# A change to a kernel

A Trainium2 kernel in raw Bass. Each change is traced through the code before it is run; then its result is given, and at the end why.

## The kernel

This version passes the check below. Parts that the changes do not touch are left out, as marked.

~~~python
from contextlib import ExitStack
import numpy as np
import concourse.bass as bass
from concourse import mybir
F32 = mybir.dt.float32
F32R = mybir.dt.float32r
BF16 = mybir.dt.bfloat16
I32 = mybir.dt.int32
ALU = mybir.AluOpType
ACT = mybir.ActivationFunctionType
AXX = mybir.AxisListType.X
P = 128
# ... lines 13 to 19 stand in the diff
class Turn:
    def __init__(self, value, least=None):
        self.value = value
        self.fixed = least is None
# ... lines 24 to 29 stand in the diff
    least = turn.least * per + more
    if turn.fixed and least <= 0:
        return
    assert least > 0
    eng.wait_ge(sem, turn.count(per, more))
class Chain:
    def __init__(self, eng, sem, per):
        self.eng, self.sem, self.per = eng, sem, per
    def begin(self, turn, done=0):
        self.turn, self.n = turn, done
    def link(self, instruction):
        self.n += 1
        instruction.then_inc(self.sem, 1)
        wait(self.eng, self.sem, self.turn, self.per, self.n)
    def end(self):
        assert self.n == self.per, (self.n, self.per)
def build(nc, x_in, w_qkva, gamma_in, router_in, w0_in, w1_in, wo_in, out):
    G, S, D = x_in.shape
    E, _, H = w0_in.shape
    CAP = (2 * S // E + 3) // 4 * 4
    KD = D // P
    TILES = S // P
    HT = TILES // 2
    T = HT * P
    NCH = 3 * D // P
    HC = -(-H // P)
    HLAST = H - (HC - 1) * P
    ROW = D + 4
    GT1, GT2, EX1, TOK = D, D + 1, D + 2, D + 3
    ESLOTS = G * CAP
    NSLOT = E * ESLOTS
# ... lines 61 to 63 left out
    WCOL = 2 * KD * P + D
    STAGES = 4
# ... lines 66 to 68 left out
    slots = nc.dram_tensor("slots", [NSLOT + 2 * S, ROW], F32, kind="Internal").ap()
    sums = nc.dram_tensor("sums", [NTOK + T, D], F32, kind="Internal").ap()
    with ExitStack() as ctx:
        def sb(name, shape, dt=F32):
            return ctx.enter_context(nc.sbuf_tensor(name, shape, dt))
        def sem(name):
            return ctx.enter_context(nc.semaphore(name))
# ... lines 76 to 84 stand in the diff
        wTlo = sb("wTlo", [P, KD, 3 * D], F32R)
        sig = sb("sig", [P, KD, T])
        y = sb("y", [P, 2, KD, T])
        z = sb("z", [P, 2, KD, T])
        x2nT = sb("x2nT", [P, KD, T])
        fill = sb("fill", [P, FJ, ROW])
        whi = sb("whi", [P, HC, WCOL], F32R)
        wlo = sb("wlo", [P, HC, WCOL], F32R)
        stage = sb("stage", [P, STAGES, WCOL])
        hhi = sb("hhi", [P, 3, T], F32R)
        hlo = sb("hlo", [P, 3, T], F32R)
        ident = sb("ident", [P, P])
        before = sb("before", [P, P], BF16)
# ... lines 98 to 105 left out
        tokid = sb("tokid", [P, TILES])
# ... lines 107 to 120 left out
        mx = sb("mx", [P, TILES])
        dl = sb("dl", [P, TILES, E])
# ... lines 123 to 125 left out
        raw = sb("raw", [P, TILES, E])
        eq = sb("eq", [P, TILES, E])
        gate = sb("gate", [P, 2, TILES])
        top = sb("top", [P, 2, TILES])
        mask = sb("mask", [P, 2, TILES, E], BF16)
        cnt1 = sb("cnt1", [P, E])
        pos = sb("pos", [P, 2, TILES, E])
# ... lines 133 to 142 stand in the diff
        hf = y[:, 0]
        bank = [ctx.enter_context(nc.psum_tensor(f"bank{i}", [P, 512], F32)) for i in range(8)]
        tA = bank[0:2]
        pa, pkv, pq = bank[2], bank[3], bank[4]
        tC = bank[5:7]
        lg = bank[7][:, 0:TILES * E]
        cum = bank[7][:, 128:128 + 2 * TILES * E]
        tot = bank[7][:, 384:384 + E]
        up = [bank[2:4], bank[5:7]]
        yb = [bank[4], bank[7]]
        x_loaded = [sem(f"x_loaded{h}") for h in range(2)]
        consts_loaded = sem("consts_loaded")
        wq_loaded = sem("wq_loaded")
        consts_made = sem("consts_made")
# ... lines 157 to 168 left out
        place_chain = sem("place_chain")
# ... lines 170 to 176 left out
        split_lo = sem("split_lo")
        a_done = sem("a_done")
        kv_done = sem("kv_done")
        q_done = sem("q_done")
        sig_done = sem("sig_done")
        scan_done = sem("scan_done")
        z_done = sem("z_done")
        back = sem("back")
        x1_done = sem("x1_done")
        stats2 = sem("stats2")
# ... lines 187 to 193 stand in the diff
        logits = sem("logits")
        shifted = sem("shifted")
        exps = sem("exps")
        masks = sem("masks")
        counted = sem("counted")
        routed = sem("routed")
        scattered = sem("scattered")
        scatter_done = sem("scatter_done")
        w_staged = [sem(f"w_staged{i}") for i in range(STAGES)]
        w_hi0 = sem("w_hi0")
        w_split0 = sem("w_split0")
# ... lines 205 to 221 left out
        apart = {eng: sem(f"apart{i}") for i, eng in enumerate((nc.sync, nc.vector, nc.gpsimd))}
        out_stored = sem("out_stored")
        block = ctx.enter_context(nc.Block())
        def stand_apart(eng):
            eng.sem_inc(apart[eng], 1)
        def xslot(g, h, j, n=1):
# ... lines 228 to 238 stand in the diff
        def experts(eng, fn):
            with eng.Fori(0, E - 1) as e:
                fn(Turn(e, 0), False)
            fn(Turn(E - 1), True)
        def weight_loads(sync, e, hc):
            n = P if hc < HC - 1 else HLAST
            c = slice(hc * P, hc * P + n)
            s = hc % STAGES
            ev = e.value
            for k, w in enumerate((w0_in, w1_in)):
                src = w[bass.ds(ev, 1), :, c].rearrange("o (k p) h -> p (o k) h", p=P)
                dst = stage[:, s, k * KD * P:(k + 1) * KD * P].rearrange("p (k h) -> p k h", k=KD)[:, :, 0:n]
                sync.dma_start(dst, src).then_inc(w_staged[s], 16)
# ... lines 252 to 257 stand in the diff
        def chunk_before(hc):
            return hc - STAGES if hc >= STAGES else max(c for c in range(HC) if c % STAGES == hc) - HC
        @block.sync
        def _(sync):
            def wait_apart(signal, turn, per, more):
                wait(sync, signal, turn, per, more)
                if not turn.fixed:
# ... lines 265 to 268 left out
            def load_x(g, h):
                if not g.fixed or g.value >= XSLOTS:
                    wait_apart(x1_stored[h], g, 16, -16 * (XSLOTS - 1))
                    wait_apart(norm2, g, 2, -2 * XSLOTS + h + 1)
# ... lines 273 to 286 left out
            sync.dma_start(wraw, w_qkva.rearrange("(c p) d -> p c d", p=P)).then_inc(wq_loaded, 16)
# ... lines 288 to 296 left out
            sync.dma_start(sums[NTOK:NTOK + T, :].rearrange("(p j) c -> p j c", p=P),
                           fill[:, :, 0:D]).then_inc(sums_tail, 16)
            for n in range(E * FT):
                sync.dma_start(slots[n * T:(n + 1) * T, :].rearrange("(p j) c -> p j c", p=P),
                               fill[:, :, :]).then_inc(prefilled, 16)
                if n == FT:
                    load_x(Turn(2), 0)
                    load_x(Turn(2), 1)
            def step(i):
                for h in range(2):
                    if not i.fixed or i.value < G + 1:
# ... lines 308 to 317 stand in the diff
                step(Turn(i))
            def load_rows(e, t):
                wait_apart(rows_free, e, FT, t + 1)
                sync.wait_ge(scatter_done, 2 * (t + 1) + FREE_SCATTER)
                src = slots[0:NSLOT, :].rearrange("(e s) c -> e s c", e=E)[bass.ds(e.value, 1), t * T:(t + 1) * T, :]
# ... lines 323 to 327 left out
            sync.wait_ge(norm2, 2 * (last_there + 1))
            load_rows(Turn(0), 0)
            sync.wait_ge(w_split0, HC)
            def expert(e, last):
                for t in range(FT):
                    if t < FT - 1:
                        load_rows(e, t + 1)
                    elif not last:
                        load_rows(e.plus(1), 0)
                        for hc in range(HC):
                            wait_apart(w_split, e, HC, HC + chunk_before(hc) + 1)
# ... lines 339 to 347 left out
        def _(pool):
            pool.sem_inc(scatter_done, FREE_SCATTER)
            pool.sem_inc(rows_free, FREE_ROWS)
            pool.memset(ident[:, :], 0.0).then_inc(consts_raw, 1)
# ... lines 352 to 361 left out
            pool.iota(fill[:, :, TOK].bitcast(I32), pattern=[[1, FJ]], base=NTOK,
                      channel_multiplier=FJ).then_inc(fill_made, 1)
            pool.iota(rank[:, :], pattern=[[-1, E]], base=E, channel_multiplier=0,
                      allow_small_or_imprecise_dtypes=True)
            pool.iota(dump[:, :], pattern=[[P, 2 * TILES]], base=NSLOT, channel_multiplier=1,
                      allow_small_or_imprecise_dtypes=True)
            pool.iota(tokid[:, :], pattern=[[P, TILES]], base=0, channel_multiplier=1,
# ... lines 369 to 381 stand in the diff
                pool.tensor_tensor(pw1[:, h, 1, :], ve1[:, h, 1, :], phalf[:, :], ALU.pow).then_inc(pow1, 1)
            def powers2(g, h):
                wait(pool, stats2, g, 2, h + 1)
                pool.tensor_tensor(sc2[:, h, :], ve2[:, h, :], nhalf[:, :], ALU.pow).then_inc(pow2, 1)
            def scatter(g, k, a, b):
# ... lines 387 to 417 stand in the diff
                pool.wait_ge(x1_stored[h], 16 * G)
            def expert(e, last):
                for t in range(FT):
                    wait(pool, y_read, e, FT * FJ, FJ * (t + 1) + FJ)
                    stand_apart(pool)
                    for j in range(FJ):
                        idx = rows2[:, t % 2, j, TOK:TOK + 1].bitcast(I32)
                        pool.indirect_dma_start(sums[:, :], bass.IndirectOffsetOnAxis(idx, 0),
                                                ysb[:, t % 2, j, :], None, compute_op=ALU.add).then_inc(added, 16)
# ... lines 427 to 430 left out
        def _(act):
            act.sem_inc(y_read, FJ)
            act.wait_ge(consts_loaded, 32)
            def sigmoid(g, h, ch):
                wait(act, a_done, g, 4, 2 * h + ch + 1)
                act.activation(sig[:, ch, :], pa[:, :], ACT.Sigmoid).then_inc(sig_done, 1)
            def normalise1(g, h):
                wait(act, fac1, g, 2, h + 1)
                wait(act, t1, g, 2, h)
                for j in range(HT):
                    last = act.activation(xn[:, j, :], xslot(g, h, j), ACT.Identity,
                                          bias=nb1[:, h, j:j + 1], scale=sc1[:, h, j:j + 1])
                last.then_inc(norm1, 1)
            def split1(g, h):
                wait(act, t1, g, 2, h + 1)
                for k in range(KD):
                    act.activation(xThi[:, h, k, :], tA[k][:, :], ACT.Copy, scale=gamma[:, k:k + 1]).then_inc(split_hi, 1)
# ... lines 448 to 463 stand in the diff
                for k in range(KD):
                    act.activation(x2nT[:, k, :], tC[k][:, :], ACT.Copy).then_inc(x2nT_done, 1)
            def exponent(g):
                wait(act, shifted, g, 1, 1)
                act.activation(ex[:, :, :], dl[:, :, :], ACT.Exp).then_inc(exps, 1)
            act.wait_ge(wq_t, 1)
# ... lines 470 to 503 stand in the diff
                    wait(act, ft, e, KD * FT, KD * t + k + 1)
                    act.activation(xThi[:, t % 2, k, :], tA[k][:, :], ACT.Copy).then_inc(fx_hi, 1)
            prepare(Turn(0), 0)
            for h in range(2):
                act.wait_ge(x1_stored[h], 16 * G)
            def next_weights(e, hc):
                staged(act, e.plus(1), hc)
                wait(act, down, e, HC * FT, HC * (FT - 1) + hc + 1 + FREE_DOWN)
                act.activation(whi[:, hc, :], stage[:, hc % STAGES, :], ACT.Copy).then_inc(w_hi, 1)
            def expert(e, last):
                for t in range(FT):
                    fetch = t == FT - 1 and not last
                    for hc in range(HC):
# ... lines 517 to 524 left out
                        act.activation(hhi[0:n, hc % 3, :], hf[0:n, hc % 2, :], ACT.Copy).then_inc(h_hi, 1)
# ... lines 526 to 540 left out
        def _(dve):
# ... lines 542 to 548 left out
            in_choose = Chain(dve, choose_chain, 14)
            in_place = Chain(dve, place_chain, 9)
            in_gate = Chain(dve, gate_chain, FT + 1)
            def statistics1(g, h):
                wait(dve, x_loaded[h], g, 16, 16)
                stand_apart(dve)
                in_stats1.begin(g, 2 * h)
                for j in range(HT):
                    last = dve.bn_stats(st1[:, h, j, :], xslot(g, h, j))
                in_stats1.link(last)
                stand_apart(dve)
                for j in range(HT):
                    last = dve.bn_aggr(mv1[:, h, j, :], st1[:, h, j, :])
                in_stats1.link(last)
                dve.tensor_scalar(ve1[:, h, 0, :], mv1[:, h, :, 1], LN_EPS, None, ALU.add)
                dve.tensor_scalar(ve1[:, h, 1, :], mv1[:, h, :, 1], float(D), None, ALU.mult).then_inc(stats1, 1)
            def factors1(g, h):
                wait(dve, pow1, g, 2, h + 1)
                in_fac1.begin(g, 4 * h)
                in_fac1.link(dve.tensor_tensor(nrm[:, :], pw1[:, h, 0, :], pw1[:, h, 1, :], ALU.mult))
                in_fac1.link(dve.tensor_scalar(rec[:, :], nrm[:, :], NORM_MIN, None, ALU.max))
                in_fac1.link(dve.reciprocal(rec[:, :], rec[:, :]))
                in_fac1.link(dve.scalar_tensor_tensor(out=sc1[:, h, :], in0=pw1[:, h, 0, :], scalar=float(D) ** 0.5,
                                                      in1=rec[:, :], op0=ALU.mult, op1=ALU.mult))
                dve.scalar_tensor_tensor(out=nb1[:, h, :], in0=mv1[:, h, :, 0], scalar=-1.0, in1=sc1[:, h, :],
                                         op0=ALU.mult, op1=ALU.mult).then_inc(fac1, 1)
            def split1(g, h):
                for k in range(KD):
                    wait(dve, split_hi, g, 4, 2 * h + k + 1)
                    dve.scalar_tensor_tensor(out=xTlo[:, h, k, :], in0=tA[k][:, :], scalar=gamma[:, k:k + 1],
                                             in1=xThi[:, h, k, :].bitcast(F32), op0=ALU.mult,
                                             op1=ALU.subtract).then_inc(split_lo, 1)
            def recurrence(g, h, ch):
                n = 2 * h + ch + 1
                wait(dve, sig_done, g, 4, n)
                wait(dve, kv_done, g, 4, n)
                dve.tensor_tensor_scan(y[:, h, ch, :], sig[:, ch, :], pkv[:, :],
                                       0.0 if h == 0 else y[:, 0, ch, T - 1:T], ALU.mult, ALU.add).then_inc(scan_done, 1)
                wait(dve, scan_done, g, 4, n)
                wait(dve, q_done, g, 4, n)
                wait(dve, back, g, 2, h - 1)
                dve.tensor_tensor(z[:, h, ch, :], pq[:, :], y[:, h, ch, :], ALU.mult).then_inc(z_done, 1)
            def residual(g, h):
                wait(dve, back, g, 2, h + 1)
                for m in range(HT // 2):
                    at = xslot(g, h, 2 * m, 2)
                    last = dve.tensor_tensor(at, at, tC[m][:, :], ALU.add)
                last.then_inc(x1_done, 1)
                wait(dve, x1_done, g, 2, h + 1)
                stand_apart(dve)
                in_stats2.begin(g, 2 * h)
                for j in range(HT):
                    last = dve.bn_stats(st2[:, h, j, :], xslot(g, h, j))
                in_stats2.link(last)
                stand_apart(dve)
                for j in range(HT):
                    last = dve.bn_aggr(mv2[:, h, j, :], st2[:, h, j, :])
                in_stats2.link(last)
                dve.tensor_scalar(ve2[:, h, :], mv2[:, h, :, 1], LN_EPS, None, ALU.add).then_inc(stats2, 1)
            def factors2(g, h):
                wait(dve, pow2, g, 2, h + 1)
                dve.scalar_tensor_tensor(out=nb2[:, h, :], in0=mv2[:, h, :, 0], scalar=-1.0, in1=sc2[:, h, :],
                                         op0=ALU.mult, op1=ALU.mult).then_inc(fac2, 1)
            def over_experts(ap):
                return ap.unsqueeze(2).to_broadcast([P, TILES, E])
# ... lines 614 to 626 stand in the diff
                for k in range(2):
                    p = raw if k == 0 else ex
                    link(dve.reduce_max(gate[:, k, :], p[:, :, :], AXX))
                    link(dve.tensor_tensor(eq[:, :, :], p[:, :, :], over_experts(gate[:, k, :]), ALU.is_equal))
                    link(dve.tensor_tensor(dl[:, :, :], eq[:, :, :], ranks, ALU.mult))
                    link(dve.reduce_max(top[:, k, :], dl[:, :, :], AXX))
                    ins = dve.tensor_tensor(mask[:, k, :, :], dl[:, :, :], over_experts(top[:, k, :]), ALU.is_equal)
                    if k == 0:
                        link(ins)
                        link(dve.scalar_tensor_tensor(
                            out=ex[:, :, :].rearrange("p t e -> p (t e)"),
                            in0=mask[:, 0, :, :].rearrange("p t e -> p (t e)"), scalar=0.0,
                            in1=raw[:, :, :].rearrange("p t e -> p (t e)"), op0=ALU.is_equal, op1=ALU.mult))
                    else:
                        ins.then_inc(masks, 1)
                in_choose.end()
            def place(g):
                wait(dve, counted, g, 1, 1)
                in_place.begin(g)
                link = in_place.link
                link(dve.tensor_scalar(cnt1[:, :], tot, float(CAP), None, ALU.min))
                dve.tensor_tensor(pos[:, 0, :, :], cum4[:, 0], mask[:, 0, :, :], ALU.mult)
                link(dve.tensor_tensor(pos[:, 1, :, :], cum4[:, 1],
                                       cnt1[:, :].unsqueeze(1).to_broadcast([P, TILES, E]), ALU.add))
# ... lines 651 to 658 stand in the diff
                                              op0=ALU.mult, op1=ALU.add))
                link(dve.scalar_tensor_tensor(out=slotf2, in0=slotf2, scalar=slotbase[:, :], in1=dump[:, :],
# ... lines 661 to 671 stand in the diff
                in_place.end()
            for k in range(KD):
                for m, (a, b) in enumerate(((0, 512), (512, NCH * P))):
                    dve.wait_ge(wq_hi, 2 * k + m + 1)
# ... lines 676 to 712 stand in the diff
                wait(dve, rows_loaded[p], e, 16 * FT // 2, 16 * (t // 2 + 1))
                dve.scalar_tensor_tensor(out=gsel[:, 0, :], in0=rows2[:, p, :, EX1], scalar=expert_no[:, :],
                                         in1=rows2[:, p, :, GT1], op0=ALU.is_equal, op1=ALU.mult)
                in_gate.begin(e, t)
                in_gate.link(dve.scalar_tensor_tensor(out=gsel[:, 1, :], in0=rows2[:, p, :, EX1],
                                                      scalar=expert_no[:, :], in1=rows2[:, p, :, GT2],
                                                      op0=ALU.not_equal, op1=ALU.mult))
                dve.tensor_tensor(gslot[:, p, :], gsel[:, 0, :], gsel[:, 1, :], ALU.add).then_inc(gate_done, 1)
                for k in range(KD):
                    wait(dve, fx_hi, e, KD * FT, KD * t + k + 1)
                    dve.tensor_tensor(xTlo[:, p, k, :], tA[k][:, :], xThi[:, p, k, :].bitcast(F32),
                                      ALU.subtract).then_inc(fx_lo, 1)
            prepare(Turn(0), 0)
            def next_weights(e, hc):
                wait(dve, w_hi, e, HC, hc + 1)
                dve.tensor_tensor(wlo[:, hc, :], stage[:, hc % STAGES, :], whi[:, hc, :].bitcast(F32),
                                  ALU.subtract).then_inc(w_split, 1)
            def expert(e, last):
                for t in range(FT):
                    fetch = t == FT - 1 and not last
                    for hc in range(HC):
# ... lines 734 to 737 left out
                        dve.tensor_tensor(hf[0:n, hc % 2, :], up[hc % 2][1][0:n, :], gel[0:n, hc % 2, :],
                                          ALU.mult).then_inc(mul_done, 1)
                        wait(dve, h_hi, e, HC * FT, c + 1)
                        dve.tensor_tensor(hlo[0:n, hc % 3, :], hf[0:n, hc % 2, :], hhi[0:n, hc % 3, :].bitcast(F32),
                                          ALU.subtract).then_inc(h_lo, 1)
# ... lines 743 to 755 left out
        def _(pe):
# ... lines 757 to 759 left out
            PARTS = ((0, 0), (0, 1), (1, 0))
            def projection(g, h, ch):
# ... lines 762 to 771 stand in the diff
                            last = pe.matmul(dst[:, :], (wThi, wTlo)[wp][:, k, cols], (xThi, xTlo)[xp][:, h, k, :],
                                             start=m == 0 and k == 0, stop=m == 2 and k == KD - 1)
                    last.then_inc(done, 1)
            def transpose1(g, h):
                wait(pe, norm1, g, 2, h + 1)
                wait(pe, split_lo, g, 4, 2 * h)
                for j in range(HT):
                    for k in range(KD):
                        last = pe.transpose(tA[k][:, j * P:(j + 1) * P], xn[:, j, k * P:(k + 1) * P], ident[:, :])
                last.then_inc(t1, 1)
            def transpose_back(g, h):
                wait(pe, z_done, g, 4, 2 * h + 2)
                if h == 0:
                    wait(pe, x2nT_done, g, 4, 0)
                else:
                    wait(pe, x1_done, g, 2, 1)
                for j in range(HT):
                    for k in range(KD):
                        at = (j % 2) * D + k * P
                        last = pe.transpose(tC[j // 2][:, at:at + P], z[:, h, k, j * P:(j + 1) * P], ident[:, :])
                last.then_inc(back, 1)
            def transpose2(g, h):
                wait(pe, norm2, g, 2, h + 1)
                if h == 0:
                    wait(pe, x1_done, g, 2, 2)
                else:
# ... lines 798 to 804 stand in the diff
                if h == 0:
                    wait(pe, shifted, g, 1, 0)
                for j in range(HT):
                    for k in range(KD):
                        at = (h * HT + j) * E
                        last = pe.matmul(lg[:, at:at + E], x2nT[:, k, j * P:(j + 1) * P], router[:, k, :],
                                         start=k == 0, stop=k == KD - 1)
                last.then_inc(logits, 1)
            def count(g):
                wait(pe, masks, g, 1, 1)
                cum4 = cum.rearrange("p (k t e) -> p k t e", k=2, e=E)
                for t in range(TILES):
                    pe.matmul(cum4[:, :, t, :], before[:, :], mask[:, :, t, :], start=True, stop=t == 0)
                    for u in range(t):
                        pe.matmul(cum4[:, :, t, :], ones[:, :], mask[:, :, u, :], start=False, stop=u == t - 1)
                for t in range(TILES):
                    last = pe.matmul(tot, ones[:, :], mask[:, 0, t, :], start=t == 0, stop=t == TILES - 1)
                last.then_inc(counted, 1)
            pe.wait_ge(wq_loaded, 16)
            for k in range(KD):
                for c in range(NCH):
                    last = pe.transpose(bank[2 * k + c // 4][:, (c % 4) * P:(c % 4 + 1) * P],
                                        wraw[:, c, k * P:(k + 1) * P], ident[:, :])
            last.then_inc(wq_t, 1)
# ... lines 829 to 858 stand in the diff
                wait(pe, rows_loaded[p], e, 16 * FT // 2, 16 * (t // 2 + 1))
                for k in range(KD):
                    for j in range(FJ):
                        last = pe.transpose(tA[k][:, j * P:(j + 1) * P], rows2[:, p, j, k * P:(k + 1) * P], ident[:, :])
                    last.then_inc(ft, 1)
            prepare(Turn(0), 0)
            pe.wait_ge(w_split0, HC)
            pe.wait_ge(z_done, 4 * G)
            pe.wait_ge(x2nT_done, 4 * G)
            def up_chunk(e, t, hc):
# ... lines 869 to 876 left out
                for w, done in ((0, up0), (1, up1)):
                    for m, (wp, xp) in enumerate(PARTS):
                        for k in range(KD):
                            at = (w * KD + k) * P
                            last = pe.matmul(up[hc % 2][w][0:n, :], (whi, wlo)[wp][:, hc, at:at + n],
                                             (xThi, xTlo)[xp][:, t % 2, k, :],
                                             start=m == 0 and k == 0, stop=m == 2 and k == KD - 1)
                    last.then_inc(done, 1)
            def down_chunk(e, t, hc):
                n = P if hc < HC - 1 else HLAST
                wait(pe, h_lo, e, HC * FT, HC * t + hc + 1)
                if hc == 0:
                    wait(pe, y_read, e, FT * FJ, FJ * t + FJ)
                    pe.wait_ge(routed, G)
                for j in range(FJ):
                    for m, (wp, xp) in enumerate(PARTS):
                        last = pe.matmul(yb[j // 2][:, (j % 2) * D:(j % 2 + 1) * D],
                                         (hhi, hlo)[xp][0:n, hc % 3, j * P:(j + 1) * P],
                                         (whi, wlo)[wp][0:n, hc, 2 * KD * P:WCOL],
# ... lines 896 to 927 left out
~~~

## The check

Each version is built for the chip and then run in the instruction-level simulator with its race detector on. The run must end, and the outputs must be finite and agree with the reference within bounds. A version can fail by a data race, a semaphore race, a deadlock, NaN or inf, wrong values, a read of memory that it has not written, or a refusal by the build. The simulator fills memory that was never written with NaN and refuses most reads of bytes that still belong to an earlier tile. The race detector takes semaphore waits and drains, with what follows from them, as order. Queue order serves between TensorE's matmuls and transposes, except in the row-tile case below; on another engine it does not order a compute instruction's write after an earlier compute instruction's read, whatever the distance. It also counts as data races, when nothing orders them, two engines on one PSUM bank and 32-partition quadrant, reads included; two matmuls from different row tiles of one tiling mode into one bank and quadrant; and two Pool instructions in which different Q7 cores both read or both write the same 16 partitions, the cores being counted from each operand's start partition. A wait on an engine's compute instruction covers its earlier compute instructions. Most reads of SBUF or PSUM bytes last written under another tensor's name are refused, padding included.

## Change 1, to the kernel above

~~~diff
--- before.py
+++ after.py
@@ -13,7 +13,7 @@
 PREPARE = 6
 LN_EPS = 1e-5
 NORM_MIN = 1e-12
-FREE_SCATTER = 1
+FREE_SCATTER = 2
 FREE_MUL = 2
 FREE_DOWN = 3
 FREE_ROWS = 2
@@ -24,6 +24,9 @@
         self.least = value if least is None else least
     def plus(self, n):
         return Turn(self.value + n, None if self.fixed else self.least + n)
+    @property
+    def parity(self):
+        return self.least % 2
     def count(self, per, more):
         return self.value * per + more
 def wait(eng, sem, turn, per, more):
@@ -76,9 +79,8 @@
         ROWS2 = 2 * FJ * ROW
         xring = sb("xring", [P, 2 * XG + ROWS2])
         assert ROWS2 >= XG
-        rows = sb("rows", [P, TILES, ROW])
+        rows = sb("rows", [P, 2, TILES, ROW])
         xn = sb("xn", [P, HT, D])
-        x2n = sb("x2n", [P, 2, HT, D])
         xThi = sb("xThi", [P, 2, KD, T], F32R)
         xTlo = sb("xTlo", [P, 2, KD, T], F32R)
         wThi = sb("wThi", [P, KD, 3 * D], F32R)
@@ -133,10 +135,10 @@
         psel = sb("psel", [P, 2, TILES])
         keep = sb("keep", [P, 2, TILES])
         slotf = sb("slotf", [P, 2, TILES])
-        sloti = sb("sloti", [P, 2, TILES], I32)
+        sloti = sb("sloti", [P, 2, 2, TILES], I32)
         gsel = sb("gsel", [P, 2, FJ])
         gslot = sb("gslot", [P, 2, FJ])
-        wraw = x2n[:, :, :, :].rearrange("p a b c -> p (a b c)")[:, 0:NCH * D].rearrange("p (c d) -> p c d", c=NCH)
+        wraw = rows[:, 0].rearrange("p j c -> p (j c)")[:, 0:NCH * D].rearrange("p (c d) -> p c d", c=NCH)
         rows2 = xring[:, 2 * XG:2 * XG + ROWS2].rearrange("p (b j c) -> p b j c", b=2, j=FJ)
         ysb = xring[:, 0:2 * FJ * D].rearrange("p (b j c) -> p b j c", b=2, j=FJ)
         gel = sig
@@ -187,7 +189,6 @@
         pow2 = sem("pow2")
         fac2 = sem("fac2")
         norm2 = sem("norm2")
-        rows_x = sem("rows_x")
         x1_stored = [sem(f"x1_stored{h}") for h in range(2)]
         t2 = sem("t2")
         x2nT_done = sem("x2nT_done")
@@ -228,11 +229,12 @@
             at = (g.value % XSLOTS) * XG + (h * HT + j) * D
             return xring[:, bass.ds(at, n * D)]
         def pipeline(eng, stage_fn):
-            for i in range(-1, 2):
+            for i in range(-2, 2):
                 stage_fn(Turn(i))
-            with eng.Fori(2, G - 1) as i:
+            with eng.Fori(2, G - 2, 2) as i:
                 stage_fn(Turn(i, 2))
-            for i in range(G - 1, G + 2):
+                stage_fn(Turn(i + 1, 3))
+            for i in range(G - 2, G + 2):
                 stage_fn(Turn(i))
         def live(i, ahead):
             return True if not i.fixed else 0 <= i.value + ahead < G
@@ -252,6 +254,7 @@
             sync.dma_start(stage[0:n, s, 2 * KD * P:WCOL],
                            wo_in[bass.ds(ev, 1), c, :].rearrange("o h m -> h (o m)")).then_inc(w_staged[s], 16)
         per_stage = [len(range(s, HC, STAGES)) for s in range(STAGES)]
+        first_chunks = {-1: range(0, 2), 0: range(2, 6), 1: range(6, HC)}
         def staged(eng, e, hc):
             s = hc % STAGES
             wait(eng, w_staged[s], e, 48 * per_stage[s], 48 * (hc // STAGES + 1))
@@ -308,10 +311,13 @@
                         store_x1(i.plus(-1), h)
                     if not i.fixed or i.value + 2 < G:
                         load_x(i.plus(2), h)
+            def first_weights(a, b):
+                for hc in range(a, b):
+                    sync.wait_ge(w_split0, chunk_before(hc) + 1)
+                    weight_loads(sync, Turn(0), hc)
+            first_weights(STAGES, 2 * STAGES)
             step(Turn(1))
-            for hc in range(STAGES, HC):
-                sync.wait_ge(w_split0, chunk_before(hc) + 1)
-                weight_loads(sync, Turn(0), hc)
+            first_weights(2 * STAGES, HC)
             with sync.Fori(2, G - 2) as i:
                 step(Turn(i, 2))
             for i in range(G - 2, G + 1):
@@ -369,13 +375,10 @@
                       allow_small_or_imprecise_dtypes=True)
             pool.memset(slotbase[:, :], float(E * ESLOTS))
             pool.memset(expert_no[:, :], 0.0).then_inc(consts_made, 1)
-            def first_weights(a, b):
-                for hc in range(a, b):
-                    staged(pool, Turn(0), hc)
-                    pool.tensor_copy(whi[:, hc, :], stage[:, hc % STAGES, :]).then_inc(w_hi0, 1)
-                    pool.wait_ge(w_hi0, hc + 1)
-                    pool.tensor_tensor(wlo[:, hc, :], stage[:, hc % STAGES, :], whi[:, hc, :].bitcast(F32),
-                                       ALU.subtract).then_inc(w_split0, 1)
+            def first_weights(hc):
+                pool.wait_ge(w_hi0, hc + 1)
+                pool.tensor_tensor(wlo[:, hc, :], stage[:, hc % STAGES, :], whi[:, hc, :].bitcast(F32),
+                                   ALU.subtract).then_inc(w_split0, 1)
             def powers1(g, h):
                 wait(pool, stats1, g, 2, h + 1)
                 pool.tensor_tensor(pw1[:, h, 0, :], ve1[:, h, 0, :], nhalf[:, :], ALU.pow)
@@ -387,31 +390,34 @@
                 if k == 0 and a == 0:
                     pool.wait_ge(prefilled, 16 * E * FT)
                     wait(pool, routed, g, 1, 1)
-                    wait(pool, rows_x, g, 1, 1)
+                    wait(pool, norm2, g, 2, 2)
                 for t in range(a, b):
-                    pool.indirect_dma_start(slots[:, :], bass.IndirectOffsetOnAxis(sloti[:, k, t:t + 1], 0),
-                                            rows[:, t, :], None).then_inc(scattered, 16)
+                    pool.indirect_dma_start(slots[:, :], bass.IndirectOffsetOnAxis(sloti[:, g.parity, k, t:t + 1], 0),
+                                            rows[:, g.parity, t, :], None).then_inc(scattered, 16)
                 if k == 1 and b == TILES:
                     wait(pool, scattered, g, 16 * 2 * TILES, 16 * 2 * TILES)
                     pool.sem_inc(scatter_done, 1)
             def step(i):
-                A, C, Dg = live(i, 1), live(i, -1), live(i, -2)
-                if A:
-                    powers1(i.plus(1), 0)
-                if C:
-                    powers2(i.plus(-1), 0)
+                S, B, Dg = live(i, 2), live(i, 0), live(i, -2)
+                first = first_chunks.get(i.value, ()) if i.fixed else ()
+                if S:
+                    powers1(i.plus(2), 0)
+                for hc in first[0:len(first) // 2]:
+                    first_weights(hc)
                 if Dg:
-                    scatter(i.plus(-2), 0, 0, TILES // 2)
-                if C:
-                    powers2(i.plus(-1), 1)
+                    scatter(i.plus(-2), 0, 0, TILES)
+                if S:
+                    powers1(i.plus(2), 1)
+                for hc in first[len(first) // 2:]:
+                    first_weights(hc)
+                if B:
+                    powers2(i, 0)
                 if Dg:
-                    scatter(i.plus(-2), 0, TILES // 2, TILES)
-                if A:
-                    powers1(i.plus(1), 1)
+                    scatter(i.plus(-2), 1, 0, TILES // 2)
+                if B:
+                    powers2(i, 1)
                 if Dg:
-                    scatter(i.plus(-2), 1, 0, TILES)
-                if i.fixed and i.value in (0, 1):
-                    first_weights(*((0, STAGES) if i.value == 0 else (STAGES, HC)))
+                    scatter(i.plus(-2), 1, TILES // 2, TILES)
             pipeline(pool, step)
             pool.wait_ge(sums_tail, 16)
             for h in range(2):
@@ -448,16 +454,11 @@
             def normalise2(g, h):
                 wait(act, fac2, g, 2, h + 1)
                 wait(act, t2, g, 2, h - 1)
-                wait(act, rows_x, g, 1, 0)
+                wait(act, scatter_done, g, 1, FREE_SCATTER - 1)
                 for j in range(HT):
-                    last = act.activation(x2n[:, h, j, :], xslot(g, h, j), ACT.Identity,
+                    last = act.activation(rows[:, g.parity, h * HT + j, 0:D], xslot(g, h, j), ACT.Identity,
                                           bias=nb2[:, h, j:j + 1], scale=sc2[:, h, j:j + 1])
                 last.then_inc(norm2, 1)
-            def copy_rows(g):
-                wait(act, scatter_done, g, 1, FREE_SCATTER)
-                wait(act, norm2, g, 2, 2)
-                act.activation(rows[:, :, 0:D], x2n[:, :, :, :].rearrange("p h j c -> p (h j) c"),
-                               ACT.Copy).then_inc(rows_x, 1)
             def read_t2(g, h):
                 wait(act, t2, g, 2, h + 1)
                 wait(act, logits, g, 2, h)
@@ -470,34 +471,42 @@
             for k in range(KD):
                 for a, b in ((0, 512), (512, NCH * P)):
                     act.activation(wThi[:, k, a:b], bank[2 * k + a // 512][:, 0:b - a], ACT.Copy).then_inc(wq_hi, 1)
+            def first_weights(hc):
+                staged(act, Turn(0), hc)
+                act.activation(whi[:, hc, :], stage[:, hc % STAGES, :], ACT.Copy).then_inc(w_hi0, 1)
             def step(i):
                 A, B, C, Dg = live(i, 1), live(i, 0), live(i, -1), live(i, -2)
-                if Dg:
-                    copy_rows(i.plus(-2))
-                if B:
-                    sigmoid(i, 0, 0)
+                first = first_chunks.get(i.value, ()) if i.fixed else ()
                 if A:
                     normalise1(i.plus(1), 0)
+                if Dg:
+                    exponent(i.plus(-2))
+                if B:
+                    sigmoid(i, 0, 0)
+                for hc in first[0:len(first) // 2]:
+                    first_weights(hc)
+                if C:
+                    normalise2(i.plus(-1), 0)
                 if B:
                     sigmoid(i, 0, 1)
-                if C:
-                    normalise2(i.plus(-1), 0)
                 if A:
                     split1(i.plus(1), 0)
+                if C:
+                    normalise2(i.plus(-1), 1)
                 if B:
                     sigmoid(i, 1, 0)
                 if C:
-                    normalise2(i.plus(-1), 1)
                     read_t2(i.plus(-1), 0)
                 if A:
                     normalise1(i.plus(1), 1)
+                if C:
+                    read_t2(i.plus(-1), 1)
                 if B:
                     sigmoid(i, 1, 1)
+                for hc in first[len(first) // 2:]:
+                    first_weights(hc)
                 if A:
                     split1(i.plus(1), 1)
-                if C:
-                    read_t2(i.plus(-1), 1)
-                    exponent(i.plus(-1))
             pipeline(act, step)
             def prepare(e, t):
                 for k in range(KD):
@@ -614,13 +623,14 @@
             lg3 = lg.rearrange("p (t e) -> p t e", e=E)
             cum4 = cum.rearrange("p (k t e) -> p k t e", k=2, e=E)
             ranks = rank[:, :].unsqueeze(1).to_broadcast([P, TILES, E])
-            def choose(g):
+            def shift(g):
                 wait(dve, logits, g, 2, 2)
                 in_choose.begin(g)
+                in_choose.link(dve.reduce_max(mx[:, :], lg3, AXX))
+                dve.tensor_tensor(dl[:, :, :], lg3, over_experts(mx[:, :]), ALU.subtract).then_inc(shifted, 1)
+            def choose(g):
+                wait(dve, exps, g, 1, 1)
                 link = in_choose.link
-                link(dve.reduce_max(mx[:, :], lg3, AXX))
-                dve.tensor_tensor(dl[:, :, :], lg3, over_experts(mx[:, :]), ALU.subtract).then_inc(shifted, 1)
-                wait(dve, exps, g, 1, 1)
                 link(dve.reduce_sum(sm[:, :], ex[:, :, :], AXX))
                 link(dve.reciprocal(rs[:, :], sm[:, :]))
                 link(dve.tensor_tensor(raw[:, :, :], ex[:, :, :], over_experts(rs[:, :]), ALU.mult))
@@ -651,8 +661,10 @@
                 link(dve.tensor_tensor(pos[:, 1, :, :], pos[:, 1, :, :], mask[:, 1, :, :], ALU.mult))
                 link(dve.reduce_sum(psel[:, :, :].rearrange("p k t -> p (k t)"),
                                     pos[:, :, :, :].rearrange("p k t e -> p (k t) e"), AXX))
-                flat = [a[:, :, :].rearrange("p k t -> p (k t)") for a in (psel, gate, keep, top, slotf, sloti)]
+                flat = [a[:, :, :].rearrange("p k t -> p (k t)")
+                        for a in (psel, gate, keep, top, slotf, sloti[:, g.parity])]
                 psel2, gate2, keep2, top2, slotf2, sloti2 = flat
+                row = rows[:, g.parity]
                 dve.scalar_tensor_tensor(out=keep2, in0=psel2, scalar=float(CAP), in1=gate2,
                                          op0=ALU.is_lt, op1=ALU.mult)
                 link(dve.scalar_tensor_tensor(out=slotf2, in0=top2, scalar=-float(ESLOTS), in1=psel2,
@@ -661,11 +673,11 @@
                                               op0=ALU.add, op1=ALU.subtract))
                 link(dve.scalar_tensor_tensor(out=slotf2, in0=keep2, scalar=0.0, in1=slotf2,
                                               op0=ALU.not_equal, op1=ALU.mult))
-                wait(dve, scatter_done, g, 1, FREE_SCATTER)
+                wait(dve, scatter_done, g, 1, FREE_SCATTER - 1)
                 dve.tensor_tensor(sloti2, slotf2, dump[:, :], ALU.add)
-                dve.tensor_copy(rows[:, :, GT1:GT2 + 1], keep[:, :, :].rearrange("p k t -> p t k"))
-                dve.tensor_scalar(rows[:, :, EX1], top[:, 0, :], -1.0, float(E), ALU.mult, ALU.add)
-                dve.tensor_copy(rows[:, :, TOK].bitcast(I32), tokid[:, :]).then_inc(routed, 1)
+                dve.tensor_copy(row[:, :, GT1:GT2 + 1], keep[:, :, :].rearrange("p k t -> p t k"))
+                dve.tensor_scalar(row[:, :, EX1], top[:, 0, :], -1.0, float(E), ALU.mult, ALU.add)
+                dve.tensor_copy(row[:, :, TOK].bitcast(I32), tokid[:, :]).then_inc(routed, 1)
                 wait(dve, routed, g, 1, 1)
                 link(dve.tensor_scalar(slotbase[:, :], slotbase[:, :], float(CAP), None, ALU.add))
                 link(dve.tensor_scalar(tokid[:, :], tokid[:, :], float(S), None, ALU.add))
@@ -676,37 +688,39 @@
                     dve.tensor_tensor(wTlo[:, k, a:b], bank[2 * k + m][:, 0:b - a],
                                       wThi[:, k, a:b].bitcast(F32), ALU.subtract).then_inc(wq_lo, 1)
             def step(i):
-                A, B, C, Dg = live(i, 1), live(i, 0), live(i, -1), live(i, -2)
+                S, A, B, C, Dg = (live(i, n) for n in (2, 1, 0, -1, -2))
+                if Dg:
+                    shift(i.plus(-2))
                 if A:
-                    statistics1(i.plus(1), 0)
+                    factors1(i.plus(1), 0)
+                if C:
+                    residual(i.plus(-1), 0)
                 if B:
                     recurrence(i, 0, 0)
+                if C:
+                    factors2(i.plus(-1), 0)
+                    residual(i.plus(-1), 1)
+                if B:
+                    recurrence(i, 0, 1)
+                if C:
+                    factors2(i.plus(-1), 1)
+                if A:
+                    split1(i.plus(1), 0)
+                    factors1(i.plus(1), 1)
+                if Dg:
+                    choose(i.plus(-2))
+                if B:
+                    recurrence(i, 1, 0)
+                if S:
+                    statistics1(i.plus(2), 0)
                 if Dg:
                     place(i.plus(-2))
-                if A:
-                    factors1(i.plus(1), 0)
-                if C:
-                    residual(i.plus(-1), 0)
-                if B:
-                    recurrence(i, 0, 1)
-                if C:
-                    factors2(i.plus(-1), 0)
-                    residual(i.plus(-1), 1)
-                if A:
-                    split1(i.plus(1), 0)
-                    statistics1(i.plus(1), 1)
-                if B:
-                    recurrence(i, 1, 0)
-                if C:
-                    factors2(i.plus(-1), 1)
-                if A:
-                    factors1(i.plus(1), 1)
+                if S:
+                    statistics1(i.plus(2), 1)
                 if B:
                     recurrence(i, 1, 1)
                 if A:
                     split1(i.plus(1), 1)
-                if C:
-                    choose(i.plus(-1))
             pipeline(dve, step)
             def prepare(e, t):
                 p = t % 2
@@ -762,10 +776,9 @@
                 n = 2 * h + ch
                 if ch == 0:
                     wait(pe, split_lo, g, 4, 2 * h + 2)
-                for dst, which, free, done in ((pa, 2, sig_done, a_done), (pkv, 1, z_done, kv_done),
-                                               (pq, 0, None, q_done)):
-                    if free is not None:
-                        wait(pe, free, g, 4, n)
+                for dst, which, free, done in ((pa, 2, sig_done, a_done), (pkv, 1, scan_done, kv_done),
+                                               (pq, 0, z_done, q_done)):
+                    wait(pe, free, g, 4, n)
                     cols = slice((which * KD + ch) * P, (which * KD + ch + 1) * P)
                     for m, (wp, xp) in enumerate(PARTS):
                         for k in range(KD):
@@ -798,7 +811,7 @@
                     wait(pe, x2nT_done, g, 4, 2)
                 for j in range(HT):
                     for k in range(KD):
-                        last = pe.transpose(tC[k][:, j * P:(j + 1) * P], x2n[:, h, j, k * P:(k + 1) * P], ident[:, :])
+                        last = pe.transpose(tC[k][:, j * P:(j + 1) * P], rows[:, g.parity, h * HT + j, k * P:(k + 1) * P], ident[:, :])
                 last.then_inc(t2, 1)
             def route(g, h):
                 wait(pe, x2nT_done, g, 4, 2 * h + 2)
@@ -829,30 +842,31 @@
             pe.wait_ge(wq_lo, 2 * KD)
             def step(i):
                 A, B, C, Dg = live(i, 1), live(i, 0), live(i, -1), live(i, -2)
+                if C:
+                    transpose_back(i.plus(-1), 0)
                 if B:
                     projection(i, 0, 0)
+                if C:
+                    transpose_back(i.plus(-1), 1)
+                if B:
+                    projection(i, 0, 1)
+                if A:
+                    transpose1(i.plus(1), 0)
+                if C:
+                    transpose2(i.plus(-1), 0)
+                if B:
+                    projection(i, 1, 0)
+                if C:
+                    route(i.plus(-1), 0)
+                    transpose2(i.plus(-1), 1)
                 if Dg:
                     count(i.plus(-2))
-                if C:
-                    transpose_back(i.plus(-1), 0)
-                if B:
-                    projection(i, 0, 1)
-                if C:
-                    transpose_back(i.plus(-1), 1)
-                if A:
-                    transpose1(i.plus(1), 0)
-                if B:
-                    projection(i, 1, 0)
-                if C:
-                    transpose2(i.plus(-1), 0)
                 if B:
                     projection(i, 1, 1)
+                if C:
+                    route(i.plus(-1), 1)
                 if A:
                     transpose1(i.plus(1), 1)
-                if C:
-                    route(i.plus(-1), 0)
-                    transpose2(i.plus(-1), 1)
-                    route(i.plus(-1), 1)
             pipeline(pe, step)
             def prepare(e, t):
                 p = t % 2
~~~

### Trace

1. Hunks in order.
- `FREE_SCATTER` goes from 1 to 2. `Turn.parity` is `least % 2`.
- `rows` and `sloti` gain a parity dimension. `x2n` and `rows_x` are removed, and `wraw` now aliases `rows[:, 0]`.
- `pipeline` starts at -2, steps its loop by 2 and ends at G-2..G+1.
- `first_chunks` is new. Sync loads chunks 4..7 before `step(Turn(1))` and chunk 8 onward after it.
- The first weight split is divided: `whi` is written on ACT, `wlo` on Pool. `scatter` waits on `norm2`.
- The Pool step now runs `powers1(i+2)`, `powers2(i)` and `scatter(i-2)`.
- `normalise2` writes `rows` directly, and `copy_rows` is gone.
- `choose` splits into `shift` and `choose`. `place` waits `FREE_SCATTER - 1`.
- `pkv` is freed by `scan_done` and `pq` by `z_done`. `transpose2` reads `rows`.
- The ACT, DVE and PE steps are reordered.

2. Parity. In the loop `Turn(i, 2)` has parity 0 and `Turn(i + 1, 3)` has parity 1, and `plus(-1)` and `plus(-2)` shift `least` along with the value. Fixed turns use their own value. The loop covers 2..G-3 when G is even. G is not printed.

3. Reuse of `rows`. `scatter_done` starts at 2 and gains 1 after all scatters of a group have landed. `normalise2(g)` and `place(g)` wait for g+1.
- For g=0 and g=1 the wait is 1 and 2, met from the start.
- For g=2 it is 3, so scatter(0) has finished, which is the previous user of parity 0.
- `transpose2(g-2)` read the same bytes. `wait(act, t2, g, 2, h - 1)` needs 2g-1 or more, which covers the 2g-2 increments of group g-2.
- `wraw` is read by the `wq_t` transposes, and `act.wait_ge(wq_t, 1)` precedes ACT's writes. DVE waits on `wq_hi`, which follows `wq_t`.
- `scatter` waits on `norm2` 2g+2 and `routed` g+1, which cover both writers.

4. `load_rows` waits `2 * (t + 1) + FREE_SCATTER`, which shifts along with the initial increment. The maximum count G+2 is reached as before.

5. Projection waits. For n = 2h+ch, `pkv` waits `scan_done` 4g+n, the previous scan, which is its only reader. `pq` waits `z_done` 4g+n. `pa` waits `sig_done`.
- Does `sigmoid` overwrite `sig[:, ch]` under an unfinished scan? The scan that read it is number n-2.
- `a_done(n)` follows in PE order the `pkv` wait of projection n-1, which needs n-1 scans, numbered 0..n-2. That includes scan n-2, so this closes.

6. Deadlock in a steady step i. The queues are interleaved as follows.
- PE `transpose_back(i-1,0)` needs `z_done` and `x2nT_done` from the previous step.
- DVE `shift(i-2)` needs `logits` from `route(i-2,1)` in the previous step. `factors1(i+1,0)` needs `powers1` from Pool step i-1.
- `residual(i-1,0)` releases `powers2(i-1,0)`, which sits in Pool step i-1 after `scatter(i-3,0)`. That scatter needs `routed(i-3)` from DVE step i-1, already issued.
- `factors2(i-1,0)` and `factors2(i-1,1)` follow, with `scatter(i-3,1,..)` between the two powers.
- `normalise2(i-1,0)` needs `scatter_done` ≥ i, that is scatter(i-3) complete. This is the last item of Pool step i-1 and comes after `powers2(i-1,1)`, which needs `residual(i-1,1)`.
- That residual needs `recurrence(i,0,0)`, which needs `sigmoid(i,0,0)`, issued before `normalise2` on ACT. It also needs `transpose_back(i-1,1)`, right after `projection(i,0,0)` on PE. Neither depends on `normalise2`, so there is no cycle.
- Pool step i starts with `powers1(i+2,0)`, which needs `statistics1(i+2,0)` late in DVE step i. Nothing earlier in that DVE step needs Pool step i.

7. Deadlock in the prologue weights.
- ACT step 0 copies chunks 2 and 3, then 4 and 5. Chunk 4 needs `w_split0` ≥ 1 and chunk 5 needs ≥ 2. Both come from Pool step -1, which needs only `statistics1(1,*)` and `w_hi0`.
- Step 1 covers chunks from 6. Chunks 6 and 7 need Pool chunks 2 and 3, which follow `powers1(2,0)`, fed by the early `load_x(Turn(2), 0)`.
- Chunk 8 onward follows sync `step(1)`, which stores x1(0,*) and then loads x(3,*) behind `norm2` ≥ 1 and ≥ 2 if XSLOTS is 3.
- `normalise2(0,0)` comes after the first half of the chunks in ACT step 1. That half is 6..7 when HC ≤ 11. HC is not printed. The stage is freed by `w_split0`, which follows `w_hi0`.

8. Bank 7 holds `lg`, `cum` and `tot`. Its PE writers are `route` and `count`, and its DVE readers are `shift` and `place`.
- The new PE order in step i is `route(i-1,0)`, `transpose2(i-1,1)`, `count(i-2)`, `projection(i,1,1)`, `route(i-1,1)`.
- `route(i-1,0)` waits `shifted` ≥ i-1, so `shift(i-2)` is done. `place(i-3)` preceded it on DVE.
- `count(i-2)` waits on `masks`, which comes after `shift`. `shift(i-1)` waits on both `logits` increments.
- Is `route(i-1,1)` ordered against `place(i-2)`, which reads `tot` and `cum4` after `counted`? Its own printed waits are `x2nT_done`, and `shifted` only for h == 0.
- `projection(i,1,1)` has n=3 and waits on `scan_done` and `z_done` 4i+3, which come from `recurrence(i,1,0)`. On DVE that is issued before `statistics1(i+2,0)` and `place(i-2)`, so it does not cover `place`.
- `x2nT_done` comes from `read_t2(i-1,1)`. Its ACT predecessors wait on `fac1` (from `factors1(i+1,1)`, before `choose`), on `t2` and `logits`, and on `scatter_done` for scatter(i-3). None of these follows `place(i-2)`.
- In the passing version `place(i-2)` came before `recurrence(i,0,1)`, so later projection waits covered it before any `route`. That cover is gone.

9. First trip, i=2. `count(0)` raises `counted` to 1, and DVE `place(0)` reads `tot` at columns 384 onward and `cum` at columns 128 onward of bank 7 on all 128 partitions. PE then runs `projection(2,1,1)` and `route(1,1)`, which writes `lg` at column `(HT + j) * E` of bank 7. No wait links the two in either direction, since `place` waits only for `counted` and its own chain. The Trainium skill, "PSUM — Partial Sum Buffer", states that two engines on one bank and quadrant collide even at disjoint columns, and the check counts this as a data race.

10. Remaining places.
- `exponent(i-2)` writes `ex` after `shifted`, which follows `choose(i-3)`.
- `in_choose` keeps its link count, with 1 in `shift` and 13 in `choose`.
- `powers1(i+2,h)` overwrites `pw1[:, h]` after `stats1`, which DVE issues after `factors1(i+1,h)`.
- In the `start` flags on bank 7, each `route` group is complete before `count` begins.

11. Weighing. Steps 3 to 7 close on printed waits, with HC and G unprinted. The unordered pair `route(i-1,1)` and `place(i-2)` on bank 7 lacks an ordering edge on every schedule from i=2. It is expected to be reported as a PSUM bank data race.

Verdict before the run: it fails with a data race (chance of passing: 7 in 100).

### Result

The version failed with a data race.

~~~text
PsumBankConflict: PSUM bank conflict (core 0): DVE READ(bank7) and the earlier PE WRITE(bank7) both use PSUM bank 7, partitions 0-31, and nothing orders them: the earlier instruction is PE instruction #421 and engine DVE is only synchronized with PE instructions through #398.
Prior Instruction I-5236 :  PE Matmult out=[dt.float32@bank7_set+48:[[512, 128], [1, 8]]] in=[dt.float32@router_set:[[16, 128], [1, 8]], dt.float32@x2nT_set+256:[[1024, 128], [1, 128]]] start_tensor_calc=True stop_tensor_calc=False tile_size=(128, 128) tile_position=(0, 0) 
Current Instruction I-3075 : DVE TensorScalarPtr wait:S[counted]>=R[DVE_tmp_2798] out=[dt.float32@cnt1_set:[[8, 128], [1, 8]]] in=[dt.float32@bank7_set+384:[[512, 128], [1, 8]], 256] op0=AluOpType.min reverse0=False op1=AluOpType.bypass reverse1=False apply_transpose=False is_tensor_scalar_addr=False is_scalar_tensor_tensor=False is_tensor_tensor_scan=False negate_second_output=False  update:S[place_chain]++1
~~~

## Trying a fix

Steps 8 and 9 found it: I-5236 (PE #421, column 48) is `route(i-1,1)`'s `lg` write, and I-3075 is `place(i-2)` reading `tot` at column 384; #398 bounds DVE's cover. `route` at h=1 needs the previous group's `routed`, which also follows both `cum4` reads.

~~~diff
--- before.py
+++ after.py
@@ -818,4 +818,6 @@
                 if h == 0:
                     wait(pe, shifted, g, 1, 0)
+                else:
+                    wait(pe, routed, g, 1, 0)
                 for j in range(HT):
                     for k in range(KD):
~~~

For `route(g, 1)` the count g covers `place(g-1)`; g=0 returns, and the loop's least is 1. The risk is deadlock, but `place(i-2)` needs `count(i-2)`, earlier on PE, and `statistics1(i+2,0)`, whose load needs at most `norm2` of group i-1, not `route(i-1,1)`. The failing run already reached `route(1,1)`, past the prologue weights. A later fault that the early stop hid remains possible. Chance of passing: 85 in 100.

The patched version passed the check.

The run confirms that `routed` closes the bank 7 race and that nothing behind it fails the check; it was not run on a chip. The patch cures the fault. It gives up overlap of `route(g,1)` with `place(g-1)` up to its `routed` increment, though the bank reads end earlier. The forecast's "at most `norm2` of group i-1" assumes that the unprinted XSLOTS is at least 3, and it rests on sync lines that are left out. It omits `x1_stored`, which `load_x` also awaits, and the `scatter_done` wait inside `place(i-2)`, which needs `scatter(i-4)`.

## Why change 1 failed

In the original kernel `place(i-2)` preceded `recurrence(i,0,1)` on DVE, and `projection(i,1,0)` awaited that recurrence's `z_done` before any `route`.

By the Trainium skill, "PSUM — Partial Sum Buffer", the two accesses collide on a chip if they overlap in time: the run completes with status 1004, and the reads can return wrong data (not run).

The trace in hindsight. Steps 8 and 9 decided it and named the reported pair, `route(i-1,1)` against `place(i-2)`.

Step 9 says "`place` waits only for `counted` and its own chain". It also waits on `scatter_done` and `routed`, both after its bank 7 reads, so the finding stands. Step 10 says "each `route` group is complete before `count` begins". `route(i-1,1)` is issued after `count(i-2)`; the true fact is that no group stays open across `count`. Step 8 lists only `route` and `count` as PE writers of bank 7. That holds inside the pipeline, but `yb[1]` is `bank[7]` too, and `down_chunk` writes it in the expert phase after `pe.wait_ge(routed, G)`. Step 7 says the half is "6..7 when HC ≤ 11"; by `len(first) // 2` that is so only for HC 10 or 11, and a smaller HC gives a shorter half, which does not hurt the argument.

Step 2 rested on the unprinted G, and step 7 on HC, XSLOTS and left-out sync lines. The patched version keeps that schedule and ran to the end in the simulator, which settles both doubts there. The message does not name the trip.

To carry over. When pipeline stages are reordered in a raw Bass kernel that packs several regions into one PSUM bank, list every engine's accesses to that bank, reads and writes alike. For each two accesses by different engines that share a 32-partition quadrant, find the waits or drains that order them in the new order. An order that came only from another stage's wait can vanish when either access moves in its queue.
